# A change to a kernel

A Trainium2 kernel in raw Bass. Each change is traced through the code before it is run; then its result is given, and at the end why.

## The inputs

From the reference program:

~~~python
kernel_name = 'mk_xattn_seq_d1_seqx_r4_a8b0ba'
_drawn_inputs = setup_inputs
def setup_inputs(seed: int=0):
    np.random.seed(seed)
    _w = jnp.asarray
    def _rec_inputs():
        import jax
        import jax.numpy as jnp
        _rk = jax.random.key(seed)
        x = -0.0003929 + 0.9999 * jax.random.normal(jax.random.fold_in(_rk, 1), (1, 2048, 256), jnp.float32)
        _lenS = 2048 - jax.random.randint(jax.random.fold_in(_rk, 7), (1,), 0, max(1, 2048 // 4) + 1, jnp.int32)
        _lenS2 = 1601 - jax.random.randint(jax.random.fold_in(_rk, 8), (1,), 0, max(1, 1601 // 4) + 1, jnp.int32)
        _ctx_1024P = jax.random.normal(jax.random.fold_in(_rk, 11), (1, 16, 256), jnp.float32)
        _ctx_1024c = jax.random.dirichlet(jax.random.fold_in(_rk, 511), 0.3 * jnp.ones((16,), jnp.float32), (1, 1601))
        _ctx_1024t = jnp.einsum('bsk,bkd->bsd', _ctx_1024c, _ctx_1024P)
        _ctx_1024t = _ctx_1024t * jax.lax.rsqrt(jnp.mean(jnp.square(_ctx_1024t)) + 1e-12) * 0.953939
        ctx_1024 = 0.000227908 + 0.99994 * (_ctx_1024t + 0.3 * jax.random.normal(jax.random.fold_in(_rk, 611), (1, 1601, 256), jnp.float32))
        itok_BxS_0_255 = jax.random.randint(jax.random.fold_in(_rk, 12), (1, 2048), 0, 64, jnp.int32)
        return (x, ctx_1024, itok_BxS_0_255)
    x, ctx_1024, itok_BxS_0_255 = _rec_inputs()
    def _L0_xattn_setup():
        import jax, jax.numpy as jnp
        import numpy as np
        import math
        EPS_RMS = 1.1920929e-07
        EPS_DEN = 1e-06
        def rmsnorm(x, gamma):
            ms = jnp.mean(x * x, axis=-1, keepdims=True)
            return x * jax.lax.rsqrt(ms + EPS_RMS) * gamma
        key = jax.random.key(seed)
        ks = jax.random.split(key, 8)
        B, T, K, D = (4, 1024, 64, 256)
        x_tokens = jax.random.normal(ks[0], (B, T, D), dtype=jnp.float32)
        ctx = jax.random.normal(ks[1], (B, K, D), dtype=jnp.float32)
        idx = jnp.sort(jax.random.randint(ks[2], (B, T), 0, K), axis=-1)
        s = 1.0 / math.sqrt(D)
        Wq = jax.random.normal(ks[3], (D, D), dtype=jnp.float32) * s
        Wk = jax.random.normal(ks[4], (D, D), dtype=jnp.float32) * s
        Wv = jax.random.normal(ks[5], (D, D), dtype=jnp.float32) * s
        Wo = jax.random.normal(ks[6], (D, D), dtype=jnp.float32) * s
        return {'x_tokens': x_tokens, 'ctx': ctx, 'ctx_index_per_token': idx, 'gamma_q': jnp.ones((D,), jnp.float32), 'gamma_kv': jnp.ones((D,), jnp.float32), 'Wq': Wq, 'Wk': Wk, 'Wv': Wv, 'Wo': Wo}
    _L0_xattn_all = _L0_xattn_setup()
    _L0_xattn_in = {k: v for k, v in _L0_xattn_all.items() if k in ('gamma_q', 'gamma_kv', 'Wq', 'Wk', 'Wv', 'Wo')}
    del _L0_xattn_all
    return {'x': x, 'ctx_1024': ctx_1024, 'itok_BxS_0_255': itok_BxS_0_255, 'L0_xattn_gamma_q': _L0_xattn_in['gamma_q'], 'L0_xattn_gamma_kv': _L0_xattn_in['gamma_kv'], 'L0_xattn_Wq': _L0_xattn_in['Wq'], 'L0_xattn_Wk': _L0_xattn_in['Wk'], 'L0_xattn_Wv': _L0_xattn_in['Wv'], 'L0_xattn_Wo': _L0_xattn_in['Wo']}
def setup_inputs(seed=0):
    import zlib
    import numpy as np
    out = dict(_drawn_inputs(seed))
    spreads = {'L0_xattn_gamma_q': (1.0, 0.2), 'L0_xattn_gamma_kv': (1.0, 0.2)}
    factors = {}
    for name, (base, spread) in spreads.items():
        noise = np.random.default_rng([zlib.crc32(name.encode()), seed]).standard_normal(out[name].shape)
        drawn = base * np.exp(spread * noise) if base else spread * noise
        out[name] = jnp.asarray(drawn.astype(out[name].dtype))
    for name, factor in factors.items():
        out[name] = (out[name] * factor).astype(out[name].dtype)
    return out
~~~

## The kernel

This version passes the check below. Parts that the changes do not touch are left out, as marked.

~~~python
from contextlib import ExitStack
import numpy as np
import concourse.bass as bass
from concourse import mybir
F32 = mybir.dt.float32
F32R = mybir.dt.float32r
I32 = mybir.dt.int32
ALU = mybir.AluOpType
ACT = mybir.ActivationFunctionType
AX_X = mybir.AxisListType.X
P = 128
EPS_RMS = 1.1920929e-07
EPS_DEN = 1e-06
HEADS = 16
NEIGHBOURS = 3
KEYS = 1601
HALF = P // 2
BLOCKS = -(-(KEYS + 1) // HALF)
ALIAS = BLOCKS * HALF - 1
ROWS = BLOCKS * HALF + 2
def local_attention(nc, x, x_t, ctx, ctx_t, index_row, index_cols, gamma_q, gamma_kv, wq_t, wkv_t, wo_t, y):
    T, D = x.shape
    HD = D // HEADS
    C = D // P
    PAIR = 2 * P
    PAIRS = T // PAIR
    LAST = PAIRS - 1
    ND = NEIGHBOURS * D
    G = 2 * ND
    NH = 2 * NEIGHBOURS * HEADS
    BOUND = EPS_DEN * HD
    SQUARE_SCALE = (BOUND / D) ** 0.5
    with ExitStack() as stack:
        def sb(name, shape, dt=F32):
            return stack.enter_context(nc.sbuf_tensor(name, shape, dt))
        def sem(name):
            return stack.enter_context(nc.semaphore(name))
        wq = sb("wq", [P, C, D])
        wkv = sb("wkv", [P, C, 2 * D])
        wo = sb("wo", [P, C, D])
# ... lines 41 to 46 stand in the diff
        key_half = sb("key_half", [P, 1])
        key = sb("key", [P, 1])
        off_centre = sb("off_centre", [P, T // P])
        reach_part = sb("reach_part", [P, 1])
        reach_max = sb("reach_max", [1, 1])
        beyond = sb("beyond", [1, 1], I32)
        cx = sb("cx", [P, NEIGHBOURS, D])
# ... lines 54 to 68 stand in the diff
        bound = sb("bound", [P, T // P])
        onehot = sb("onehot", [P, T], F32R)
        q = sb("q", [P, 2, 2, D])
        prod = sb("prod", [P, G])
# ... lines 73 to 78 left out
        weight_n = sb("weight_n", [P, 2, NH])
        wv = sb("wv", [P, 2, G])
        part = sb("part", [P, 2, D])
# ... lines 82 to 92 stand in the diff
        ps_v = stack.enter_context(nc.psum_tensor("ps_v", [P, G], F32))
        ps_qy = stack.enter_context(nc.psum_tensor("ps_qy", [P, 2, D], F32))
        ps_t = stack.enter_context(nc.psum_tensor("ps_t", [P, C, PAIR], F32))
        in_index_part = sem("in_index_part")
        in_cx = sem("in_cx")
        in_cx_t = sem("in_cx_t")
        in_index = sem("in_index")
        in_index_rest = sem("in_index_rest")
        in_k = sem("in_k")
        in_v = sem("in_v")
        in_q = sem("in_q")
# ... lines 104 to 109 stand in the diff
        key_half_ready = sem("key_half_ready")
        key_ready = sem("key_ready")
        off_centre_ready = sem("off_centre_ready")
        part_max_ready = sem("part_max_ready")
        part_max_turned = sem("part_max_turned")
        max_ready = sem("max_ready")
        beyond_ready = sem("beyond_ready")
        wq_ready = sem("wq_ready")
# ... lines 118 to 132 stand in the diff
        bound_ready = sem("bound_ready")
        k_picked = sem("k_picked")
        v_picked = sem("v_picked")
# ... lines 136 to 143 left out
        v_weighed = sem("v_weighed")
# ... lines 145 to 147 left out
        turned_copied = sem("turned_copied")
        y_ready = sem("y_ready")
# ... lines 150 to 154 left out
        last_turned_copied = [sem("last_turned_copied_0"), sem("last_turned_copied_1")]
        last_y_ready = sem("last_y_ready")
        last_finished = sem("last_finished")
        far_in = sem("far_in")
# ... lines 159 to 190 stand in the diff
        x_t_tiles = x_t.rearrange("(c p) t -> p c t", p=P)
# ... lines 192 to 210 stand in the diff
            sp.dma_start(wq[:], wq_t.rearrange("(c p) n -> p c n", p=P)).then_inc(in_q, 16)
            def load(p):
                if p >= 2:
                    sp.wait_ge(in_x[p % 2], 32 * (p // 2))
                    sp.wait_ge(q_ready, p - 1)
                sp.dma_start(xt[:, p % 2], x_t_tiles[:, :, p * PAIR:(p + 1) * PAIR]).then_inc(in_x[p % 2], 16)
                sp.dma_start(xs[:, 2 * p:2 * p + 2], x_tiles[:, 2 * p:2 * p + 2]).then_inc(in_x[p % 2], 16)
            def store(p):
                sp.wait_ge(finished, p + 1)
                sp.dma_start(y_tiles[:, 2 * p:2 * p + 2], xs[:, 2 * p:2 * p + 2]).then_inc(stored, 16)
            load(0)
            sp.dma_start(wkv[:, :, D:2 * D], wkv_t_tiles[:, :, D:2 * D]).then_inc(in_v, 16)
            load(1)
            sp.dma_start(index_all[:, PAIR:T], index_row[:, PAIR:T].broadcast_to([P, T - PAIR])).then_inc(in_index_rest, 16)
            sp.dma_start(wo[:], wo_t.rearrange("(c p) n -> p c n", p=P)).then_inc(in_o, 16)
# ... lines 226 to 242 stand in the diff
                store(p)
            for a in range(2):
                sp.wait_ge(last_finished, a + 1)
                n = 2 * LAST + a
                sp.dma_start(y_tiles[:, n], xs[:, n]).then_inc(stored, 16)
            sp.wait_ge(stored, 16 * (PAIRS + 1))
        @block.scalar
# ... lines 250 to 282 stand in the diff
                    reach(act, bound_ready, n)
                    nc.scalar.activation(x_sq[:], xs[:, n], ACT.Square, scale=SQUARE_SCALE,
                                         accum_out=bound[:, n:n + 1]).then_inc(bound_ready, 1)
            def copy_q(p):
                act.wait_ge(q_ready, p + 1)
                reach(act, multiplied, p - 1)
                nc.scalar.activation(q[:, p % 2], ps_qy[:], ACT.Copy).then_inc(q_copied, 1)
            def copy_turned(p):
                act.wait_ge(turned, p + 1)
                reach(act, y_ready, p - 1)
                nc.scalar.activation(o_t[:, p % 2], ps_t[:], ACT.Copy).then_inc(turned_copied, 1)
            def copy_y(p):
                act.wait_ge(y_ready, p + 1)
                reach(act, finished, p - 1)
                nc.scalar.activation(y_sb[:, p % 2], ps_qy[:], ACT.Copy).then_inc(y_copied, 1)
            def weigh(p):
                act.wait_ge(scored, 2 * p + 2)
                reach(act, weighed, p)
                nc.scalar.activation(positive[:], score[:, p % 2], ACT.Relu).then_inc(clipped, 1)
# ... lines 302 to 311 stand in the diff
                if 1 <= p <= PAIRS:
                    weigh(p - 1)
                if p >= 4:
                    copy_y(p - 4)
                if 3 <= p <= LAST + 2:
                    copy_turned(p - 3)
                if p + 2 <= LAST:
# ... lines 319 to 359 stand in the diff
            nc.vector.tensor_reduce(reach_part[:], off_centre[:], AX_X, ALU.max,
                                    apply_absolute_value=True).then_inc(part_max_ready, 1)
            dve.wait_ge(key_int_ready, 1)
            nc.vector.tensor_scalar(key_half[:], key_int[:], float(HALF), -float(HALF), ALU.is_ge,
# ... lines 364 to 377 stand in the diff
                dve.wait_ge(in_index_rest, 16)
                dve.wait_ge(in_index, 16)
                nc.vector.memset(far_k[:], 0.0).then_inc(far_cleared, 1)
                nc.vector.memset(far_v[:], 0.0).then_inc(far_cleared, 1)
# ... lines 382 to 396 stand in the diff
                                                ALU.mult).then_inc(far_alias_ready, 1)
                        dve.wait_ge(far_alias_ready, (b - 1) * PAIRS + p + 1)
                        nc.vector.scalar_tensor_tensor(out=far_index[:], in0=pair_index, scalar=KEYS + 1.0,
                                                       in1=far_alias[:], op0=ALU.min, op1=ALU.add).then_inc(far_index_ready, 1)
                        dve.wait_ge(far_index_ready, (b - 1) * PAIRS + p + 1)
                        nc.vector.tensor_scalar(far_onehot[:], far_index[:], far_key[:, 0:1], None,
                                                ALU.is_equal).then_inc(far_onehot_ready, 1)
                        dve.wait_ge(far_picked, (b - 1) * PAIRS + p + 1)
                        for far, ps in ((far_k, ps_k), (far_v, ps_v)):
# ... lines 406 to 420 stand in the diff
                    if p <= LAST:
                        dve.wait_ge(k_picked, p + 1)
                        nc.vector.tensor_tensor(ps_k[:], ps_k[:], far_k[:, p], ALU.add).then_inc(far_k_joined, 1)
                        dve.wait_ge(far_k_joined, p + 1)
                    if p >= 2:
                        dve.wait_ge(v_picked, p - 1)
                        ps = values_bank(p - 2)
                        nc.vector.tensor_tensor(ps[:], ps[:], far_v[:, p - 2], ALU.add).then_inc(far_v_joined, 1)
                        dve.wait_ge(far_v_joined, p - 1)
            def multiply_keys(p):
                dve.wait_ge(k_picked, p + 1)
                dve.wait_ge(q_copied, p + 1)
                reach(dve, scored, 2 * p)
                nc.vector.tensor_tensor(prod[:].rearrange(by_pair, a=2, j=NEIGHBOURS),
                                        ps_k[:].rearrange(by_pair, a=2, j=NEIGHBOURS),
                                        q[:, p % 2].unsqueeze(2).to_broadcast([P, 2, NEIGHBOURS, D]),
                                        ALU.mult).then_inc(multiplied, 1)
            def sum_heads(p, a):
                dve.wait_ge(multiplied, p + 1)
                reach(dve, clipped, p - 1)
                nc.vector.tensor_reduce(score[:, p % 2, a * NH // 2:(a + 1) * NH // 2],
                                        prod[:, a * ND:(a + 1) * ND].rearrange("p (n d) -> p n d", d=HD), AX_X,
                                        ALU.add).then_inc(scored, 1)
            def sum_weights(p):
                dve.wait_ge(weighed, p + 1)
                nc.vector.tensor_reduce(total[:].rearrange("p (a h) -> p a h", a=2),
                                        weight[:].rearrange("p (a j h) -> p a h j", a=2, j=NEIGHBOURS), AX_X,
                                        ALU.add).then_inc(totalled, 1)
            def bound_total(p):
                dve.wait_ge(totalled, p + 1)
                dve.wait_ge(bound_ready, 2 * p + 2)
                nc.vector.scalar_tensor_tensor(out=total_b[:].rearrange("p (a h) -> p a h", a=2),
                                               in0=bound[:, 2 * p:2 * p + 2].unsqueeze(2).to_broadcast([P, 2, HEADS]),
                                               scalar=BOUND * EPS_RMS,
                                               in1=total[:].rearrange("p (a h) -> p a h", a=2), op0=ALU.add,
                                               op1=ALU.max).then_inc(bounded, 1)
            def invert_total(p):
                dve.wait_ge(bounded, p + 1)
                nc.vector.reciprocal(inverse[:], total_b[:]).then_inc(inverted, 1)
            def normalise(p):
                dve.wait_ge(inverted, p + 1)
                reach(dve, v_weighed, 2 * p - 2)
                nc.vector.tensor_tensor(weight_n[:, p % 2].rearrange("p (a j h) -> p a j h", a=2, j=NEIGHBOURS),
                                        weight[:].rearrange("p (a j h) -> p a j h", a=2, j=NEIGHBOURS),
                                        inverse[:].rearrange("p (a h) -> p a h", a=2).unsqueeze(2).to_broadcast([P, 2, NEIGHBOURS, HEADS]),
                                        ALU.mult).then_inc(normalised, 1)
            def weigh_values(p, a):
                dve.wait_ge(normalised, p + 1)
                dve.wait_ge(v_picked, p + 1)
                reach(dve, summed, p - 1)
                nc.vector.tensor_tensor(wv[:, p % 2, a * ND:(a + 1) * ND].rearrange("p (n d) -> p n d", d=HD),
                                        values_bank(p)[:, a * ND:(a + 1) * ND].rearrange("p (n d) -> p n d", d=HD),
                                        weight_n[:, p % 2, a * NH // 2:(a + 1) * NH // 2].unsqueeze(2).to_broadcast([P, NH // 2, HD]),
                                        ALU.mult).then_inc(v_weighed, 1)
            for p in range(PAIRS):
                join_far(p)
                multiply_keys(p)
                sum_heads(p, 0)
                if p >= 1:
# ... lines 480 to 488 stand in the diff
                    weigh_values(p - 2, 0)
                if p >= 1:
                    invert_total(p - 1)
                if p >= 2:
                    weigh_values(p - 2, 1)
# ... lines 494 to 503 stand in the diff
            weigh_values(LAST, 0)
            weigh_values(LAST, 1)
            w = wv[:, LAST % 2].rearrange(by_pair, a=2, j=NEIGHBOURS)
            dve.wait_ge(summed, LAST)
            dve.wait_ge(turned, LAST - 1)
            for a in range(2):
                dve.wait_ge(v_weighed, 2 * LAST + a + 1)
                nc.vector.tensor_tensor(part[:, a], w[:, a, 0], w[:, a, 1], ALU.add).then_inc(last_half_summed, 1)
# ... lines 512 to 524 stand in the diff
            nc.gpsimd.affine_select(out=ident[:], in_=ident[:], compare_op=ALU.not_equal, fill=1.0, base=0,
                                    pattern=[[-1, P]], channel_multiplier=1).then_inc(ident_ready, 1)
            def sum_neighbours(p):
                pool.wait_ge(v_weighed, 2 * p + 2)
                reach(pool, summed, p)
                w = wv[:, p % 2].rearrange(by_pair_pool, a=2, j=NEIGHBOURS)
                nc.gpsimd.tensor_tensor(part[:], w[:, :, 0], w[:, :, 1], ALU.add).then_inc(half_summed, 1)
                pool.wait_ge(half_summed, p + 1)
                reach(pool, turned, p - 1)
                nc.gpsimd.tensor_tensor(o[:, p % 2], part[:], w[:, :, 2], ALU.add).then_inc(summed, 1)
            def add_x(p):
                pool.wait_ge(y_copied, p + 1)
                nc.gpsimd.tensor_tensor(xs[:, 2 * p:2 * p + 2], xs[:, 2 * p:2 * p + 2], y_sb[:, p % 2],
                                        ALU.add).then_inc(finished, 1)
            by_pair_pool = "p (a j d) -> p a j d"
            for p in range(LAST + 2):
                if p < LAST:
                    sum_neighbours(p)
                if p >= 2:
# ... lines 544 to 566 stand in the diff
                pe.wait_ge(in_x[p % 2], 32 * (p // 2 + 1))
                if p == 0:
                    pe.wait_ge(wq_ready, C)
                reach(pe, q_copied, p)
                reach(pe, y_copied, p - 5)
                for a in range(2):
                    for c in range(C):
                        last = nc.tensor.matmul(ps_qy[:, a], xt[:, p % 2, c, a * P:(a + 1) * P], wq[:, c],
                                                start=c == 0, stop=c == C - 1)
                last.then_inc(q_ready, 1)
# ... lines 577 to 589 stand in the diff
                for a in range(2):
                    for c in range(C):
                        last = nc.tensor.transpose(ps_t[:, c, a * P:(a + 1) * P], o[:, p % 2, a, c * P:(c + 1) * P], ident[:])
                last.then_inc(turned, 1)
            def project_out(p):
                pe.wait_ge(turned_copied, p + 1)
                pe.wait_ge(q_copied, min(p + 6, PAIRS))
                reach(pe, y_copied, p)
                if p == 0:
                    pe.wait_ge(in_o, 16)
                for a in range(2):
                    for c in range(C):
# ... lines 602 to 635 stand in the diff
                if p + 1 <= LAST:
                    pick_keys(p + 1)
                if p >= 3:
# ... lines 639 to 659 stand in the diff
                    last = nc.tensor.matmul(last_y[a], o_t[:, LAST % 2, c, a * P:(a + 1) * P], wo[:, c],
                                            start=c == 0, stop=c == C - 1)
                last.then_inc(last_y_ready, 1)
def kernel(x, ctx_1024, itok_BxS_0_255, L0_xattn_gamma_q, L0_xattn_gamma_kv, L0_xattn_Wq, L0_xattn_Wk, L0_xattn_Wv,
# ... lines 664 to 668 left out
    zeros = np.zeros((ROWS - len(ctx) - 2, ctx.shape[1]), ctx.dtype)
    ctx = np.concatenate([zeros[:1], ctx, zeros, ctx[:1]])
    index = np.asarray(itok_BxS_0_255)
    arrays = {
# ... lines 673 to 677 left out
        "index_cols": index.reshape(P, -1),
# ... lines 679 to 692 left out
~~~

## The check

Each version is built for the chip and then run in the instruction-level simulator with its race detector on. The run must end, and the outputs must be finite and agree with the reference within bounds. A version can fail by a data race, a semaphore race, a deadlock, NaN or inf, wrong values, a read of memory that it has not written, or a refusal by the build. The simulator fills memory that was never written with NaN and refuses most reads of bytes that still belong to an earlier tile.

## Change 1, to the kernel above

~~~diff
--- before.py
+++ after.py
@@ -41,6 +41,8 @@
         gq = sb("gq", [P, C])
         gkv = sb("gkv", [P, C])
         ident = sb("ident", [P, P])
+        zeros = sb("zeros", [P, P])
+        zeros_root = sb("zeros_root", [P, 1])
         index_all = sb("index_all", [P, T], I32)
         index_part = sb("index_part", [P, T // P], I32)
         key_int = sb("key_int", [P, 1], I32)
@@ -54,15 +56,14 @@
         cx_sq = sb("cx_sq", [P, D])
         cx_t = sb("cx_t", [P, C, HALF + 2])
         cx_tg = sb("cx_tg", [P, C, NEIGHBOURS, 2, HALF])
+        table = sb("table", [P, 2, ND], F32R)
         sums = sb("sums", [P, NEIGHBOURS])
-        mean = sb("mean", [P, NEIGHBOURS])
+        mean_4th = sb("mean_4th", [P, NEIGHBOURS])
+        half_root = sb("half_root", [P, NEIGHBOURS])
+        half_root_inv = sb("half_root_inv", [P, NEIGHBOURS])
+        ratio = sb("ratio", [P, NEIGHBOURS])
         root = sb("root", [P, NEIGHBOURS])
-        root_inv = sb("root_inv", [P, NEIGHBOURS])
-        ratio = sb("ratio", [P, NEIGHBOURS])
-        root_2 = sb("root_2", [P, NEIGHBOURS])
         rescale = sb("rescale", [P, NEIGHBOURS])
-        scaled = sb("scaled", [P, 2, ND])
-        table = sb("table", [P, 2, ND], F32R)
         xs = sb("xs", [P, T // P, D])
         xt = sb("xt", [P, 2, C, PAIR])
         x_sq = sb("x_sq", [P, D])
@@ -82,11 +83,16 @@
         o = sb("o", [P, 2, 2, D])
         o_t = sb("o_t", [P, 2, C, PAIR])
         y_sb = sb("y_sb", [P, 2, 2, D])
+        far_cx = sb("far_cx", [P, NEIGHBOURS, D])
+        far_cx_t = sb("far_cx_t", [P, C, HALF + 2])
+        far_cx_tg = prod[:, 0:C * NEIGHBOURS * P].rearrange("p (c j a v) -> p c j a v", c=C, j=NEIGHBOURS, a=2)
+        far_table = sb("far_table", [P, 2, ND], F32R)
+        far_rescale = sb("far_rescale", [P, NEIGHBOURS])
         far_key = sb("far_key", [P, 1])
         far_onehot = sb("far_onehot", [P, PAIR], F32R)
         far_alias = sb("far_alias", [P, PAIR])
         far_index = sb("far_index", [P, PAIR])
-        far_start = sb("far_start", [P, 2])
+        far_start = sb("far_start", [P, 1])
         far_k = sb("far_k", [P, PAIRS, G])
         far_v = sb("far_v", [P, PAIRS, G])
         ps_k = stack.enter_context(nc.psum_tensor("ps_k", [P, G], F32))
@@ -104,6 +110,7 @@
         in_o = sem("in_o")
         in_x = [sem("in_x_even"), sem("in_x_odd")]
         stored = sem("stored")
+        zeros_ready = sem("zeros_ready")
         ident_zero = sem("ident_zero")
         ident_ready = sem("ident_ready")
         key_int_ready = sem("key_int_ready")
@@ -118,15 +125,15 @@
         cx_tg_ready = sem("cx_tg_ready")
         rows_squared = sem("rows_squared")
         mean_ready = sem("mean_ready")
+        half_root_ready = sem("half_root_ready")
+        half_root_inv_ready = sem("half_root_inv_ready")
+        ratio_ready = sem("ratio_ready")
         root_ready = sem("root_ready")
-        root_inv_ready = sem("root_inv_ready")
-        ratio_ready = sem("ratio_ready")
-        root_2_ready = sem("root_2_ready")
         rescale_ready = sem("rescale_ready")
-        projected = sem("projected")
-        scaled_ready = sem("scaled_ready")
-        rounded = sem("rounded")
-        table_ready = sem("table_ready")
+        k_table = dict(projected=sem("k_projected"), rounded=sem("k_rounded"), ready=sem("k_table_ready"))
+        v_table = dict(projected=sem("v_projected"), rounded=sem("v_rounded"), ready=sem("v_table_ready"))
+        far_v_table = dict(projected=sem("far_v_projected"), rounded=sem("far_v_rounded"),
+                           ready=sem("far_v_table_ready"))
         onehot_ready = sem("onehot_ready")
         q_ready = sem("q_ready")
         q_copied = sem("q_copied")
@@ -159,32 +166,12 @@
         far_cleared = sem("far_cleared")
         far_key_ready = sem("far_key_ready")
         far_alias_ready = sem("far_alias_ready")
-        far_clamped = sem("far_clamped")
         far_index_ready = sem("far_index_ready")
-        far_cx_tg_ready = sem("far_cx_tg_ready")
-        far_rows_squared = sem("far_rows_squared")
-        far_mean_ready = sem("far_mean_ready")
-        far_root_ready = sem("far_root_ready")
-        far_root_inv_ready = sem("far_root_inv_ready")
-        far_ratio_ready = sem("far_ratio_ready")
-        far_root_2_ready = sem("far_root_2_ready")
-        far_rescale_ready = sem("far_rescale_ready")
-        far_projected = sem("far_projected")
-        far_scaled = sem("far_scaled")
-        far_rounded = sem("far_rounded")
-        far_table_ready = sem("far_table_ready")
         far_onehot_ready = sem("far_onehot_ready")
         far_picked = sem("far_picked")
         far_added = sem("far_added")
         far_k_joined = sem("far_k_joined")
         far_v_joined = sem("far_v_joined")
-        near_steps = dict(tg=cx_tg_ready, squared=rows_squared, mean=mean_ready, root=root_ready,
-                          root_inv=root_inv_ready, ratio=ratio_ready, root_2=root_2_ready, rescale=rescale_ready,
-                          projected=projected, scaled=scaled_ready, rounded=rounded, table=table_ready)
-        far_steps = dict(tg=far_cx_tg_ready, squared=far_rows_squared, mean=far_mean_ready, root=far_root_ready,
-                         root_inv=far_root_inv_ready, ratio=far_ratio_ready, root_2=far_root_2_ready,
-                         rescale=far_rescale_ready, projected=far_projected, scaled=far_scaled, rounded=far_rounded,
-                         table=far_table_ready)
         block = stack.enter_context(nc.Block())
         x_tiles = x.rearrange("(n p) d -> p n d", p=P)
         y_tiles = y.rearrange("(n p) d -> p n d", p=P)
@@ -192,19 +179,18 @@
         ctx_t_tiles = ctx_t.rearrange("(c p) k -> p c k", p=P)
         wkv_t_tiles = wkv_t.rearrange("(c p) n -> p c n", p=P)
         ctx3 = bass.AP(tensor=ctx.tensor, offset=ctx.offset, ap=[[D, BLOCKS * HALF], [D, NEIGHBOURS], [1, D]])
-        TABLE_STEPS = 2 * NEIGHBOURS
         FAR_LOADS = 3 * 16
+        WARM_UPS = 8
         def reach(eng, semaphore, value):
             if not isinstance(value, int) or value > 0:
                 eng.wait_ge(semaphore, value)
         BANK = 512
-        last_t = ps_v[:, 0:D].rearrange("p (c t) -> p c t", c=C)
-        last_y = [ps_v[:, BANK:BANK + D], ps_v[:, 2 * BANK:2 * BANK + D]]
+        last_t = [ps_v[:, a * BANK:a * BANK + D].rearrange("p (c t) -> p c t", c=C) for a in range(2)]
+        last_y = [ps_v[:, 2 * BANK:2 * BANK + D], ps_k[:, 0:D]]
         def values_bank(p):
             return ps_k if p == LAST else ps_v
         @block.sync
         def _(sp):
-            sp.dma_start(index_part[:], index_cols).then_inc(in_index_part, 16)
             sp.dma_start(cx[0:HALF], ctx3[0:HALF]).then_inc(in_cx, 16)
             sp.dma_start(cx[HALF:P], ctx3[0:HALF]).then_inc(in_cx, 16)
             sp.dma_start(wkv[:, :, 0:D], wkv_t_tiles[:, :, 0:D]).then_inc(in_k, 16)
@@ -226,17 +212,12 @@
             sp.wait_ge(beyond_ready, 1)
             is_beyond = sp.value_load(beyond[0:1, 0:1], min_val=0, max_val=1)
             with sp.If(is_beyond > 0):
-                sp.wait_ge(in_cx, 32)
-                sp.wait_ge(in_cx_t, 32)
                 with sp.Fori(1, BLOCKS) as b:
-                    sp.wait_ge(far_table_ready, (b - 1) * TABLE_STEPS + 1)
-                    sp.dma_start(cx_t[:], ctx_t_tiles[:, :, bass.ds(b * HALF, HALF + 2)]).then_inc(far_in, 16)
-                    sp.dma_start(cx[0:HALF], ctx3[bass.ds(b * HALF, HALF)]).then_inc(far_in, 16)
-                    sp.dma_start(cx[HALF:P], ctx3[bass.ds(b * HALF, HALF)]).then_inc(far_in, 16)
-                sp.wait_ge(far_table_ready, (BLOCKS - 1) * TABLE_STEPS + 1)
-                sp.dma_start(cx_t[:], ctx_t_tiles[:, :, 0:HALF + 2]).then_inc(far_in, 16)
-                sp.dma_start(cx[0:HALF], ctx3[0:HALF]).then_inc(far_in, 16)
-                sp.dma_start(cx[HALF:P], ctx3[0:HALF]).then_inc(far_in, 16)
+                    sp.wait_ge(cx_tg_ready, b * C)
+                    sp.dma_start(far_cx_t[:], ctx_t_tiles[:, :, bass.ds(b * HALF, HALF + 2)]).then_inc(far_in, 16)
+                    sp.wait_ge(rows_squared, b * NEIGHBOURS)
+                    sp.dma_start(far_cx[0:HALF], ctx3[bass.ds(b * HALF, HALF)]).then_inc(far_in, 16)
+                    sp.dma_start(far_cx[HALF:P], ctx3[bass.ds(b * HALF, HALF)]).then_inc(far_in, 16)
             for p in range(2, PAIRS):
                 load(p)
             for p in range(LAST):
@@ -250,33 +231,37 @@
         def _(act):
             act.dma_start(cx_t[:], ctx_t_tiles[:, :, 0:HALF + 2]).then_inc(in_cx_t, 16)
             act.dma_start(gkv[:], gamma_kv).then_inc(in_cx_t, 16)
+            act.dma_start(index_part[:], index_cols).then_inc(in_index_part, 16)
             act.dma_start(gq[:], gamma_q).then_inc(in_q, 16)
             act.dma_start(index_all[:, 0:PAIR], index_row[:, 0:PAIR].broadcast_to([P, PAIR])).then_inc(in_index, 16)
-            def row_roots(arrived, count, steps, n):
-                act.wait_ge(arrived, count)
+            def row_roots(rows, n):
                 for j in range(NEIGHBOURS):
-                    reach(act, steps["squared"], n * NEIGHBOURS + j + (steps is far_steps))
-                    nc.scalar.activation(cx_sq[:], cx[:, j], ACT.Square,
-                                         accum_out=sums[:, j:j + 1]).then_inc(steps["squared"], 1)
-                act.wait_ge(steps["mean"], n + 1)
-                nc.scalar.activation(root[:], mean[:], ACT.Sqrt).then_inc(steps["root"], 1)
-            def round_table(kv, steps, n):
+                    reach(act, rows_squared, n * NEIGHBOURS + j)
+                    nc.scalar.activation(cx_sq[:], rows[:, j], ACT.Square,
+                                         accum_out=sums[:, j:j + 1]).then_inc(rows_squared, 1)
+                act.wait_ge(mean_ready, n + 1)
+                nc.scalar.activation(half_root[:], mean_4th[:], ACT.Sqrt).then_inc(half_root_ready, 1)
+            def round_table(to, kv, scale, steps, n):
+                ps = (ps_k, ps_v)[kv]
                 for j in range(NEIGHBOURS):
-                    act.wait_ge(steps["scaled"], n * TABLE_STEPS + kv * NEIGHBOURS + j + 1)
-                    nc.scalar.activation(table[:, kv, j * D:(j + 1) * D], scaled[:, kv, j * D:(j + 1) * D],
-                                         ACT.Copy).then_inc(steps["rounded"], 1)
+                    act.wait_ge(steps["projected"], n * 2 + j // 2 + 1)
+                    nc.scalar.activation(to[:, kv, j * D:(j + 1) * D], ps[:, j * D:(j + 1) * D], ACT.Copy,
+                                         scale=scale[:, j:j + 1]).then_inc(steps["rounded"], 1)
+            act.wait_ge(zeros_ready, 1)
+            nc.scalar.activation(zeros_root[:], zeros[:, 0:1], ACT.Sqrt)
+            act.wait_ge(in_cx, 32)
+            row_roots(cx, 0)
+            act.wait_ge(rescale_ready, 1)
+            round_table(table, 0, rescale, k_table, 0)
             act.wait_ge(beyond_ready, 1)
             is_beyond = act.value_load(beyond[0:1, 0:1], min_val=0, max_val=1)
             with act.If(is_beyond > 0):
-                act.wait_ge(in_cx_t, 32)
-                nc.scalar.activation(cx_sq[:, 0:1], gkv[:, 0:1], ACT.Square).then_inc(far_rows_squared, 1)
                 with act.Fori(1, BLOCKS) as b:
-                    row_roots(far_in, b * FAR_LOADS, far_steps, b - 1)
-                    round_table(0, far_steps, b - 1)
-                    round_table(1, far_steps, b - 1)
-                act.wait_ge(far_in, BLOCKS * FAR_LOADS)
-                act.wait_ge(far_rows_squared, 1 + (BLOCKS - 1) * NEIGHBOURS)
-            row_roots(in_cx, 32, near_steps, 0)
+                    act.wait_ge(far_in, b * FAR_LOADS)
+                    row_roots(far_cx, b)
+                    act.wait_ge(rescale_ready, b + 1)
+                    round_table(far_table, 0, far_rescale, k_table, b)
+                    round_table(far_table, 1, far_rescale, far_v_table, b - 1)
             def squares(p):
                 act.wait_ge(in_x[p % 2], 32 * (p // 2 + 1))
                 for n in (2 * p, 2 * p + 1):
@@ -302,10 +287,9 @@
                 act.wait_ge(clipped, p + 1)
                 reach(act, normalised, p)
                 nc.scalar.activation(weight[:], positive[:], ACT.Square).then_inc(weighed, 1)
-            round_table(0, near_steps, 0)
             copy_q(0)
             squares(0)
-            round_table(1, near_steps, 0)
+            round_table(table, 1, rescale, v_table, 0)
             copy_q(1)
             squares(1)
             for p in range(PAIRS + 3):
@@ -319,41 +303,36 @@
                     copy_q(p + 2)
                     squares(p + 2)
             act.wait_ge(last_turned, 1)
-            nc.scalar.activation(o_t[:, LAST % 2, :, 0:P], ps_t[:, :, 0:P], ACT.Copy).then_inc(last_turned_copied[0], 1)
+            nc.scalar.activation(o_t[:, LAST % 2, :, 0:P], last_t[0], ACT.Copy).then_inc(last_turned_copied[0], 1)
         @block.vector
         def _(dve):
-            def scale_context(arrived, count, steps):
-                dve.wait_ge(arrived, count)
+            def scale_context(to, columns):
                 for c in range(C):
-                    first = cx_t[:, c, 0:HALF]
+                    first = columns[:, c, 0:HALF]
                     around = bass.AP(tensor=first.tensor, offset=first.offset,
                                      ap=[first.ap[0], [1, NEIGHBOURS], [0, 2], [1, HALF]])
-                    nc.vector.tensor_scalar(cx_tg[:, c], around, gkv[:, c:c + 1], None,
-                                            ALU.mult).then_inc(steps["tg"], 1)
-            def invert_norm(steps, n):
-                dve.wait_ge(steps["squared"], (n + 1) * NEIGHBOURS + (steps is far_steps))
-                nc.vector.tensor_scalar(mean[:], sums[:], 1.0 / D, EPS_RMS, ALU.mult, ALU.add).then_inc(steps["mean"], 1)
-                dve.wait_ge(steps["root"], n + 1)
-                nc.vector.reciprocal(root_inv[:], root[:]).then_inc(steps["root_inv"], 1)
-                dve.wait_ge(steps["root_inv"], n + 1)
-                nc.vector.tensor_tensor(ratio[:], mean[:], root_inv[:], ALU.mult).then_inc(steps["ratio"], 1)
-                dve.wait_ge(steps["ratio"], n + 1)
-                nc.vector.tensor_tensor(root_2[:], root[:], ratio[:], ALU.add).then_inc(steps["root_2"], 1)
-                dve.wait_ge(steps["root_2"], n + 1)
-                nc.vector.reciprocal(rescale[:], root_2[:]).then_inc(steps["rescale"], 1)
-                dve.wait_ge(steps["rescale"], n + 1)
-            def fill_table(kv, steps, n):
+                    nc.vector.tensor_scalar(to[:, c], around, gkv[:, c:c + 1], None,
+                                            ALU.mult).then_inc(cx_tg_ready, 1)
+            def take_mean(n):
+                dve.wait_ge(rows_squared, (n + 1) * NEIGHBOURS)
+                nc.vector.tensor_scalar(mean_4th[:], sums[:], 0.25 / D, 0.25 * EPS_RMS, ALU.mult, ALU.add).then_inc(mean_ready, 1)
+            def invert_norm(to, n):
+                dve.wait_ge(half_root_ready, n + 1)
+                nc.vector.reciprocal(half_root_inv[:], half_root[:]).then_inc(half_root_inv_ready, 1)
+                dve.wait_ge(half_root_inv_ready, n + 1)
+                nc.vector.tensor_tensor(ratio[:], mean_4th[:], half_root_inv[:], ALU.mult).then_inc(ratio_ready, 1)
+                dve.wait_ge(ratio_ready, n + 1)
+                nc.vector.tensor_tensor(root[:], half_root[:], ratio[:], ALU.add).then_inc(root_ready, 1)
+                dve.wait_ge(root_ready, n + 1)
+                nc.vector.reciprocal(to[:], root[:]).then_inc(rescale_ready, 1)
+            def fill_table(to, kv, scale, steps, n):
                 ps = (ps_k, ps_v)[kv]
-                first = n * TABLE_STEPS + kv * NEIGHBOURS
-                for j in range(NEIGHBOURS):
-                    dve.wait_ge(steps["projected"], n * 4 + kv * 2 + j // 2 + 1)
-                    nc.vector.tensor_scalar(scaled[:, kv, j * D:(j + 1) * D], ps[:, j * D:(j + 1) * D],
-                                            rescale[:, j:j + 1], 2.0, ALU.mult, ALU.mult).then_inc(steps["scaled"], 1)
                 for j in range(NEIGHBOURS):
                     at = slice(j * D, (j + 1) * D)
-                    dve.wait_ge(steps["rounded"], first + j + 1)
-                    nc.vector.tensor_tensor(table[HALF:P, kv, at], scaled[HALF:P, kv, at],
-                                            table[HALF:P, kv, at].bitcast(F32), ALU.subtract).then_inc(steps["table"], 1)
+                    dve.wait_ge(steps["rounded"], n * NEIGHBOURS + min(j // 2 * 2 + 2, NEIGHBOURS))
+                    nc.vector.scalar_tensor_tensor(out=to[HALF:P, kv, at], in0=ps[HALF:P, at],
+                                                   scalar=scale[HALF:P, j:j + 1], in1=to[HALF:P, kv, at].bitcast(F32),
+                                                   op0=ALU.mult, op1=ALU.subtract).then_inc(steps["ready"], 1)
             dve.wait_ge(in_index_part, 16)
             nc.vector.tensor_scalar(off_centre[:], index_part[:], -(HALF - 1) / 2, None, ALU.add).then_inc(off_centre_ready, 1)
             dve.wait_ge(off_centre_ready, 1)
@@ -364,14 +343,25 @@
                                     ALU.mult).then_inc(key_half_ready, 1)
             dve.wait_ge(key_half_ready, 1)
             nc.vector.tensor_tensor(key[:], key_int[:], key_half[:], ALU.add).then_inc(key_ready, 1)
-            dve.wait_ge(part_max_turned, 1)
-            nc.vector.tensor_reduce(reach_max[:], ps_t[0:1, 0, 0:P], AX_X, ALU.max).then_inc(max_ready, 1)
-            dve.wait_ge(max_ready, 1)
-            nc.vector.tensor_scalar(beyond[:], reach_max[:], float(HALF // 2), None, ALU.is_gt).then_inc(beyond_ready, 1)
-            dve.wait_ge(key_ready, 1)
             def find(first, end):
                 nc.vector.tensor_scalar(onehot[:, first:end], index_all[:, first:end], key[:, 0:1], None,
                                         ALU.is_equal).then_inc(onehot_ready, 1)
+            dve.wait_ge(in_cx_t, 32)
+            scale_context(cx_tg, cx_t)
+            dve.wait_ge(part_max_turned, 1)
+            nc.vector.tensor_reduce(reach_max[:], ps_t[0:1, 0, 0:P], AX_X, ALU.max).then_inc(max_ready, 1)
+            take_mean(0)
+            dve.wait_ge(max_ready, 1)
+            nc.vector.tensor_scalar(beyond[:], reach_max[:], float(HALF // 2), None, ALU.is_gt).then_inc(beyond_ready, 1)
+            invert_norm(rescale, 0)
+            dve.wait_ge(key_ready, 1)
+            dve.wait_ge(in_index, 16)
+            find(0, PAIR)
+            dve.wait_ge(in_q, 32)
+            for c in range(C):
+                nc.vector.tensor_scalar(wq[:, c], wq[:, c], gq[:, c:c + 1], None, ALU.mult).then_inc(wq_ready, 1)
+            dve.wait_ge(rescale_ready, 1)
+            fill_table(table, 0, rescale, k_table, 0)
             dve.wait_ge(beyond_ready, 1)
             is_beyond = dve.value_load(beyond[0:1, 0:1], min_val=0, max_val=1)
             with dve.If(is_beyond > 0):
@@ -382,15 +372,18 @@
                 nc.vector.tensor_copy(far_key[:], key[:]).then_inc(far_key_ready, 1)
                 dve.wait_ge(far_cleared, 2)
                 dve.wait_ge(far_key_ready, 1)
-                nc.vector.memset(far_start[:, 0:1], 0.0).then_inc(far_added, 1)
-                nc.vector.memset(far_start[:, 1:2], 0.0).then_inc(far_table_ready, 1)
+                dve.wait_ge(k_table["ready"], NEIGHBOURS)
+                nc.vector.memset(far_start[:], 0.0).then_inc(far_added, 1)
                 with dve.Fori(1, BLOCKS) as b:
-                    scale_context(far_in, b * FAR_LOADS, far_steps)
+                    dve.wait_ge(far_in, b * FAR_LOADS)
+                    scale_context(far_cx_tg, far_cx_t)
                     nc.vector.tensor_scalar(far_key[:], far_key[:], float(HALF), None, ALU.add).then_inc(far_key_ready, 1)
                     dve.wait_ge(far_key_ready, b + 1)
-                    invert_norm(far_steps, b - 1)
-                    fill_table(0, far_steps, b - 1)
-                    fill_table(1, far_steps, b - 1)
+                    take_mean(b)
+                    invert_norm(far_rescale, b)
+                    dve.wait_ge(rescale_ready, b + 1)
+                    fill_table(far_table, 0, far_rescale, k_table, b)
+                    fill_table(far_table, 1, far_rescale, far_v_table, b - 1)
                     with dve.Fori(0, PAIRS) as p:
                         pair_index = index_all[:, bass.ds(p * PAIR, PAIR)]
                         nc.vector.tensor_scalar(far_alias[:], pair_index, -1.0, ALIAS + 1.0, ALU.is_equal,
@@ -406,15 +399,6 @@
                             at = far[:, bass.ds(p, 1)].rearrange("p a g -> p (a g)")
                             nc.vector.tensor_tensor(at, at, ps[:], ALU.add).then_inc(far_added, 1)
                 dve.wait_ge(far_added, 1 + 2 * PAIRS * (BLOCKS - 1))
-                dve.wait_ge(far_in, BLOCKS * FAR_LOADS)
-            scale_context(in_cx_t, 32, near_steps)
-            dve.wait_ge(in_q, 32)
-            for c in range(C):
-                nc.vector.tensor_scalar(wq[:, c], wq[:, c], gq[:, c:c + 1], None, ALU.mult).then_inc(wq_ready, 1)
-            dve.wait_ge(in_index, 16)
-            find(0, PAIR)
-            invert_norm(near_steps, 0)
-            fill_table(0, near_steps, 0)
             by_pair = "p (a j d) -> p a j d"
             def join_far(p):
                 with dve.If(is_beyond > 0):
@@ -480,9 +464,9 @@
                     sum_weights(p - 1)
                 sum_heads(p, 1)
                 if p == 0:
-                    fill_table(1, near_steps, 0)
                     dve.wait_ge(in_index_rest, 16)
                     find(PAIR, T)
+                    fill_table(table, 1, rescale, v_table, 0)
                 if p >= 1:
                     bound_total(p - 1)
                 if p >= 2:
@@ -494,10 +478,10 @@
                 if p >= 1:
                     normalise(p - 1)
             join_far(LAST + 1)
+            sum_weights(LAST)
             weigh_values(LAST - 1, 0)
-            sum_weights(LAST)
+            bound_total(LAST)
             weigh_values(LAST - 1, 1)
-            bound_total(LAST)
             invert_total(LAST)
             normalise(LAST)
             join_far(LAST + 2)
@@ -512,13 +496,15 @@
                 dve.wait_ge(last_half_summed, a + 1)
                 nc.vector.tensor_tensor(o[:, LAST % 2, a], part[:, a], w[:, a, 2], ALU.add).then_inc(last_summed, 1)
             dve.wait_ge(last_turned, 2)
-            nc.vector.tensor_copy(o_t[:, LAST % 2, :, P:PAIR], last_t[:]).then_inc(last_turned_copied[1], 1)
+            dve.wait_ge(y_ready, LAST - 1)
+            nc.vector.tensor_copy(o_t[:, LAST % 2, :, P:PAIR], last_t[1]).then_inc(last_turned_copied[1], 1)
             for a in range(2):
                 dve.wait_ge(last_y_ready, a + 1)
                 n = 2 * LAST + a
                 nc.vector.tensor_tensor(xs[:, n], xs[:, n], last_y[a], ALU.add).then_inc(last_finished, 1)
         @block.gpsimd
         def _(pool):
+            nc.gpsimd.memset(zeros[:], 0.0).then_inc(zeros_ready, 1)
             nc.gpsimd.memset(ident[:], 0.0).then_inc(ident_zero, 1)
             nc.gpsimd.iota(key_int[:], [[0, 1]], base=0, channel_multiplier=1).then_inc(key_int_ready, 1)
             pool.wait_ge(ident_zero, 1)
@@ -544,23 +530,22 @@
                     add_x(p - 2)
         @block.tensor
         def _(pe):
-            def project_context(kv, steps, n):
+            def project_context(columns, kv, steps):
                 ps = (ps_k, ps_v)[kv]
-                pe.wait_ge(steps["tg"], (n + 1) * C)
                 for j in range(NEIGHBOURS):
                     for c in range(C):
-                        rows = cx_tg[:, c, j].rearrange("p a v -> p (a v)")
+                        rows = columns[:, c, j].rearrange("p a v -> p (a v)")
                         last = nc.tensor.matmul(ps[:, j * D:(j + 1) * D], rows, wkv[:, c, kv * D:(kv + 1) * D],
                                                 start=c == 0, stop=c == C - 1)
                     if j > 0:
                         last.then_inc(steps["projected"], 1)
-            def pick(ps, onehots, kv):
+            def pick(ps, onehots, rows, kv):
                 for a in range(2):
                     at = a * ND
                     while at < (a + 1) * ND:
                         end = min((a + 1) * ND, (at // BANK + 1) * BANK)
                         last = nc.tensor.matmul(ps[:, at:end], onehots[:, a * P:(a + 1) * P],
-                                                table[:, kv, at - a * ND:end - a * ND], start=True, stop=True)
+                                                rows[:, kv, at - a * ND:end - a * ND], start=True, stop=True)
                         at = end
                 return last
             def project_q(p):
@@ -577,13 +562,13 @@
             def pick_keys(p):
                 pe.wait_ge(onehot_ready, 1 if p == 0 else 2)
                 reach(pe, multiplied, p)
-                pick(ps_k, onehot[:, p * PAIR:(p + 1) * PAIR], 0).then_inc(k_picked, 1)
+                pick(ps_k, onehot[:, p * PAIR:(p + 1) * PAIR], table, 0).then_inc(k_picked, 1)
             def pick_values(p):
                 if p == LAST:
                     pe.wait_ge(multiplied, PAIRS)
                 else:
                     reach(pe, v_weighed, 2 * p)
-                pick(values_bank(p), onehot[:, p * PAIR:(p + 1) * PAIR], 1).then_inc(v_picked, 1)
+                pick(values_bank(p), onehot[:, p * PAIR:(p + 1) * PAIR], table, 1).then_inc(v_picked, 1)
             def turn(p):
                 pe.wait_ge(summed, p + 1)
                 reach(pe, turned_copied, p)
@@ -602,34 +587,37 @@
                         last = nc.tensor.matmul(ps_qy[:, a], o_t[:, p % 2, c, a * P:(a + 1) * P], wo[:, c],
                                                 start=c == 0, stop=c == C - 1)
                 last.then_inc(y_ready, 1)
+            pe.wait_ge(zeros_ready, 1)
+            for _ in range(WARM_UPS):
+                nc.tensor.matmul(ps_v[:, 0:P], zeros[:], zeros[:], start=True, stop=True)
             pe.wait_ge(part_max_ready, 1)
             pe.wait_ge(ident_ready, 1)
             nc.tensor.transpose(ps_t[0:1, 0, 0:P], reach_part[:], ident[:]).then_inc(part_max_turned, 1)
+            pe.wait_ge(in_k, 16)
+            pe.wait_ge(cx_tg_ready, C)
+            project_context(cx_tg, 0, k_table)
+            project_q(0)
             pe.wait_ge(beyond_ready, 1)
             is_beyond = pe.value_load(beyond[0:1, 0:1], min_val=0, max_val=1)
-            pe.wait_ge(in_k, 16)
             with pe.If(is_beyond > 0):
                 pe.wait_ge(in_v, 16)
                 with pe.Fori(1, BLOCKS) as b:
                     pe.wait_ge(far_added, (b - 1) * (2 * PAIRS) + 1)
-                    project_context(0, far_steps, b - 1)
-                    project_context(1, far_steps, b - 1)
+                    pe.wait_ge(cx_tg_ready, (b + 1) * C)
+                    project_context(far_cx_tg, 0, k_table)
+                    project_context(far_cx_tg, 1, far_v_table)
                     with pe.Fori(0, PAIRS) as p:
-                        pe.wait_ge(far_table_ready, b * TABLE_STEPS + 1)
+                        pe.wait_ge(far_v_table["ready"], b * NEIGHBOURS)
                         pe.wait_ge(far_onehot_ready, (b - 1) * PAIRS + p + 1)
                         pe.wait_ge(far_added, ((b - 1) * PAIRS + p) * 2 + 1)
-                        pick(ps_k, far_onehot, 0)
-                        pick(ps_v, far_onehot, 1).then_inc(far_picked, 1)
+                        pick(ps_k, far_onehot, far_table, 0)
+                        pick(ps_v, far_onehot, far_table, 1).then_inc(far_picked, 1)
                 pe.wait_ge(far_added, 1 + 2 * PAIRS * (BLOCKS - 1))
-            project_context(0, near_steps, 0)
-            project_q(0)
-            pe.wait_ge(table_ready, NEIGHBOURS)
+            pe.wait_ge(k_table["ready"], NEIGHBOURS)
             pick_keys(0)
             pe.wait_ge(in_v, 16)
-            project_context(1, near_steps, 0)
+            project_context(cx_tg, 1, v_table)
             project_q(1)
-            pe.wait_ge(table_ready, TABLE_STEPS)
-            pick_values(0)
             for p in range(PAIRS):
                 if p >= 4:
                     project_out(p - 4)
@@ -639,21 +627,22 @@
                     turn(p - 3)
                 if p + 2 <= LAST:
                     project_q(p + 2)
-                if p >= 2:
+                if p == 1:
+                    pe.wait_ge(v_table["ready"], NEIGHBOURS)
+                if p >= 1:
                     pick_values(p - 1)
             pick_values(LAST)
             for p in (LAST - 3, LAST - 2):
                 project_out(p)
                 turn(p + 1)
-            project_out(LAST - 1)
-            pe.wait_ge(turned_copied, LAST)
             pe.wait_ge(v_weighed, 2 * LAST)
             for a in range(2):
                 pe.wait_ge(last_summed, a + 1)
                 for c in range(C):
-                    to = ps_t[:, c, 0:P] if a == 0 else last_t[:, c]
-                    last = nc.tensor.transpose(to, o[:, LAST % 2, a, c * P:(c + 1) * P], ident[:])
+                    last = nc.tensor.transpose(last_t[a][:, c], o[:, LAST % 2, a, c * P:(c + 1) * P], ident[:])
                 last.then_inc(last_turned, 1)
+            project_out(LAST - 1)
+            pe.wait_ge(v_weighed, 2 * PAIRS)
             for a in range(2):
                 pe.wait_ge(last_turned_copied[a], 1)
                 for c in range(C):
~~~

### Trace

1. The hunks, in order.
- New `zeros`, `zeros_root`; `scaled` removed; norm temporaries renamed.
- New `far_cx`, `far_cx_t`, `far_table`, `far_rescale`; `far_cx_tg` aliases `prod[:, 0:768]`.
- Semaphores: `zeros_ready`, three table dicts; far step semaphores merged into the near ones.
- `last_t` moves to `ps_v` banks 0 and 1; `last_y` to `ps_v` bank 2 and `ps_k` bank 0.
- `index_part` load moves from SP to ACT; far loads get their own buffers.
- ACT: warm-up Sqrt; `round_table` reads PSUM with a scale; the K table moves before the branch.
- DVE: `fill_table` is one `scalar_tensor_tensor` from PSUM; set-up reordered; tail reordered with a new `y_ready` wait.
- POOL: `zeros` memset. PE: eight warm-ups into `ps_v[:, 0:P]`, `pick_values(0)` moves to p == 1, tail reordered.

2. Numbers. T=2048, D=256, C=2, PAIR=256, PAIRS=8, LAST=7, ND=768, G=1536. `ps_k` and `ps_v` take 3 banks each, `ps_qy` and `ps_t` one each: 8, unchanged. Indices lie in 0..63, so |index − 31.5| ≤ 31.5, not above 32; `beyond` is 0 and the far branch does not run on these inputs. SBUF: added `far_cx` 3072, `far_cx_t` 528, `far_table` 6144, `zeros` 512 bytes; removed `scaled` 6144. Net growth is about 4 KiB; declarations are left out, so no total is formed.

3. Warm-ups. `zeros` is written by POOL, and ACT and PE both run `wait_ge(zeros_ready, 1)`. `zeros_root` is written once and never read. The warm-up matmuls write `ps_v` bank 0; the next writer is PE's `project_context(cx_tg, 1, v_table)` with `start=c == 0`. The Trainium skill, "PSUM — Partial Sum Buffer", states that matmuls start and complete in program order, and the first reader waits on `v_projected`, raised by a later matmul.

4. Norm chain. ACT waits `in_cx` 32, squares three times with `rows_squared` 0, 1, 2 between. `take_mean(0)` waits 3. ACT waits `mean_ready` 1; each `invert_norm` step waits on its producer. With m = mean + eps: `half_root` = √m/2, `ratio` = (m/4)/(√m/2) = √m/2, `root` = √m, `rescale` = 1/√m. The old code gave 2/(2√m), the same value. Both ACT and DVE wait `rescale_ready` 1 before using it as a pointer scalar.

5. Can the set-up lock? `part_max_ready` is raised before `scale_context`; PE transposes, DVE reduces. PE needs `cx_tg_ready` 2 (raised), then `wq_ready` 2, raised by DVE after `invert_norm`, which needs ACT's Sqrt, which needs only `take_mean(0)`. ACT then needs `k_projected`, raised before `project_q(0)`. No cycle forms.

6. K table, ACT against PE in `ps_k`. j=0 covers columns 0..255 and j=1 256..511, both bank 0; j=2 covers 512..767, bank 1. `projected` rises after j=1 (1) and j=2 (2). ACT waits `j // 2 + 1` = 1, 1, 2, so it reads bank 0 only after both groups end, while PE writes bank 1. j=1's `start` clears bits in bank 0 after j=0's group has ended, which leaves the data.

7. ACT against DVE in the same bank? DVE waits `rounded` ≥ `min(j // 2 * 2 + 2, 3)` = 2, 2, 3. At 2 both ACT reads of bank 0 are complete and ACT is in bank 1; at 3 bank 1 is free. The in-place update of `table[64:128]` follows ACT's write by the same wait, and the three j slices are disjoint. One tensor input is PSUM; in0, scalar and in1 all start at partition 64. Value: rows 64..127 hold ps·scale minus the rounded copy, as before. `pick_keys(0)` overwrites `ps_k` behind `k_table["ready"]` 3.

8. V table. ACT order: `copy_q(0)`, `squares(0)`, `round_table(table, 1, ...)` waiting `v_projected` 1, 1, 2. PE raises these after `pick_keys(0)`. DVE at p=0 runs `find(PAIR, T)` then `fill_table`, waiting `v_rounded`. PE at p=0: `pick_keys(1)` needs `onehot_ready` 2 and `multiplied` 1; `project_q(2)` needs `q_copied` 2, which ACT raises after rounding, with no DVE wait in the rounding. At p=1 `pe.wait_ge(v_table["ready"], NEIGHBOURS)` precedes `pick_values(0)`. p=1..7 pick values 0..6, then `pick_values(LAST)`: eight increments. `weigh_values(0, ·)` first runs at DVE p=2, needing `v_picked` 1, which depends on `multiplied` 2 only.

9. Tail, `last_t` in `ps_v`. `weigh_values(6, ·)` is the last reader of `ps_v`; `pe.wait_ge(v_weighed, 2 * LAST)` = 14 covers it. ACT reads bank 0 after `last_turned` 1 while PE writes bank 1; DVE reads bank 1 after `last_turned` 2. The removed `turned_copied` ≥ 7 wait protected `ps_t`, which the tail no longer writes; `project_out(6)` waits 7 itself.

10. Tail, `o_t` slot 1 (LAST % 2). The previous content is pair 5, read by `project_out(5)`, which raises `y_ready` to 6. DVE's copy waits `y_ready` ≥ `LAST - 1` = 6. ACT's copy of columns 0:P has no such line beside it, but ACT's loop reaches p=9 with `copy_y(5)` waiting `y_ready` 6 and p=10 with `copy_y(6)` waiting 7. Its write also follows `copy_turned(5)`, complete since PE waited `turned_copied` 6 before raising `y_ready` 6.

11. Does moving `project_out(6)` after the last transposes lock? It needs `turned_copied` 7 (ACT p=9, after `turn(6)`), `q_copied` 8, `y_copied` 6 (ACT p=9). The transposes need `last_summed`, from DVE, which waits `summed` 7 and `turned` 6. POOL raises `summed` 7 at p=6 before `add_x(4)`, `add_x(5)`, `add_x(6)`; it never needs `y_ready` 7 first. ACT's `copy_y(6)` needs `y_ready` 7 and `finished` 5; then ACT copies `last_t[0]`, and PE's wait on `last_turned_copied[0]` comes after `project_out(6)`. The chain completes.

12. `o` slot 1: DVE writes after `turned` 6, the read by `turn(5)`. `last_y[0]` is `ps_v` bank 2, free since step 9. `last_y[1]` is `ps_k` bank 0, read by `weigh_values(7, 0)`; the new `pe.wait_ge(v_weighed, 2 * PAIRS)` = 16 closes it. DVE adds wait `last_y_ready` 1, 2 in different banks.

13. DVE reorder: `sum_weights(7)`, `bound_total(7)`, `invert_total(7)` keep their producer waits. `sum_weights(7)` now directly follows `normalise(6)` and writes `total`, last read by `bound_total(6)`, complete through `bounded` ≥ 7 in `invert_total(6)`. `weighed` 8 needs `normalised` 7, already issued. `gkv` is covered by `in_cx_t` 32, `gq` and `wq` by `in_q` 32, `key` by `key_ready`.

14. Far branch, built but not run. Merged counts agree by hand: `cx_tg_ready` (b+1)·2, `rows_squared` (b+1)·3, `k_projected` 2b+1, 2b+2. The symbolic `rows_squared` waits of `row_roots` pass through `reach`; at b=1 all values are positive.

15. Weighing. No certain fault appears on the executed path. The riskiest new access is DVE and ACT both reading `ps_k`/`ps_v` while filling the tables, closed by the `min(j // 2 * 2 + 2, NEIGHBOURS)` wait; next is ACT's write of `o_t` slot 1, closed by `copy_y`. Residual risk lies in SBUF space and the build of the new operands. The forecast is a pass.

Verdict before the run: it passes the check (chance of passing: 77 in 100).

### Result

The version passed the check.

## Why change 1 passed

A near version failed with a data race:

~~~text
PsumBankConflict: PSUM bank conflict (core 0): DVE READ(ps_k) and the earlier Activation READ(ps_k) both use PSUM bank 0, partitions 64-95, and nothing orders them: the earlier instruction is Activation instruction #12 and engine DVE is only synchronized with Activation instructions through #11.
Prior Instruction I-165 : ACT Activation wait:S[k_projected]>=1 out=[dt.float32r@table_set+256:[[1536, 128], [1, 256]]] in=[dt.float32@ps_k_set+256:[[1536, 128], [1, 256]], 0, dt.float32@rescale_set+1:[[3, 128], [1, 1]], 0] func=ActivationFunctionType.Copy  update:S[k_rounded]++1
[cut]
~~~

From that version to this one:

~~~diff
--- before.py
+++ after.py
@@ -215,6 +215,6 @@
                 with sp.Fori(1, BLOCKS) as b:
                     sp.wait_ge(cx_tg_ready, b * C)
+                    sp.dma_start(far_cx_t[:], ctx_t_tiles[:, :, bass.ds(b * HALF, HALF + 2)]).then_inc(far_in, 16)
                     sp.wait_ge(rows_squared, b * NEIGHBOURS)
-                    sp.dma_start(far_cx_t[:], ctx_t_tiles[:, :, bass.ds(b * HALF, HALF + 2)]).then_inc(far_in, 16)
                     sp.dma_start(far_cx[0:HALF], ctx3[bass.ds(b * HALF, HALF)]).then_inc(far_in, 16)
                     sp.dma_start(far_cx[HALF:P], ctx3[bass.ds(b * HALF, HALF)]).then_inc(far_in, 16)
@@ -330,5 +330,5 @@
                 for j in range(NEIGHBOURS):
                     at = slice(j * D, (j + 1) * D)
-                    dve.wait_ge(steps["rounded"], n * NEIGHBOURS + j + 1)
+                    dve.wait_ge(steps["rounded"], n * NEIGHBOURS + min(j // 2 * 2 + 2, NEIGHBOURS))
                     nc.vector.scalar_tensor_tensor(out=to[HALF:P, kv, at], in0=ps[HALF:P, at],
                                                    scalar=scale[HALF:P, j:j + 1], in1=to[HALF:P, kv, at].bitcast(F32),
~~~

The change lets both ScalarE and VectorE read the projected table straight from `ps_k` and `ps_v`. With D=256, slice j=0 is columns 0..255 and j=1 is 256..511, both in bank 0; j=2 is in bank 1. The Trainium skill, "PSUM — Partial Sum Buffer", states that two engines on the same bank and quadrant collide, read against read included, even at disjoint columns.

The line that keeps this right is `dve.wait_ge(steps["rounded"], n * NEIGHBOURS + min(j // 2 * 2 + 2, NEIGHBOURS))`, which gives 2, 2, 3 at n=0. VectorE enters bank 0 only after both ScalarE reads of it are complete.

The near version waited `n * NEIGHBOURS + j + 1`, which gives 1, 2, 3. At j=0 VectorE read bank 0 after one rounding. The message names the earlier access: I-165, reading `ps_k_set+256` and updating `k_rounded`, the j=1 copy, Activation #12, while DVE was synchronized only through #11. The DVE instruction is cut from the message; it is likely the j=0 `scalar_tensor_tensor`, whose `ps[HALF:P, at]` starts in partitions 64-95.

The kernel before the change avoided this because only VectorE read these projections from PSUM, into `scaled`. The other hunk of the near diff, which moves the `far_cx_t` load, lies in the far branch. The far branch is not run with indices 0..63, and no chip run is shown.

The trace in hindsight. Step 7 decided it: waits 2, 2, 3 against j=0 and j=1 sharing bank 0, the line the near version lacked.

Step 2 is true in "Net growth is about 4 KiB": it omits `far_start` and small tiles, which is harmless, and 3072 + 528 + 6144 + 512 − 6144 = 4112 holds. The false words are in step 8, "`v_picked` 1, which depends on `multiplied` 2 only": it also needs `v_table["ready"]` 3 and `q_copied` 3 for `project_q(3)`.

The result settles the space and operand doubts of step 15; step 14's far counts are not run.

To carry over. When a change makes ScalarE and VectorE both read one PSUM tensor slice by slice, map each slice to its 512-column bank and check that the second engine's access is ordered against every access of the first engine to that bank and quadrant, not only the matching slice.
